# A change to a kernel

A Trainium2 kernel in raw Bass. Each change is traced through the code before it is run; then its result is given, and at the end why.

## The inputs

From the reference program:

~~~python
kernel_name = 'mk_macaron_d2_jaxref_r8_43f048'
~~~

The reference program's inputs, by name, type and shape:

~~~text
L0_attn_x: float32 [4, 512, 256]
L0_attn_Wq: float32 [256, 256]
L0_attn_bq: float32 [256]
L0_attn_Bq: float32 [16, 256]
L0_attn_Aq: float32 [256, 16]
L0_attn_Wk: float32 [256, 256]
L0_attn_bk: float32 [256]
L0_attn_Bk: float32 [16, 256]
L0_attn_Ak: float32 [256, 16]
L0_attn_Wv: float32 [256, 256]
L0_attn_bv: float32 [256]
L0_attn_Bv: float32 [16, 256]
L0_attn_Av: float32 [256, 16]
L0_attn_Wo: float32 [256, 256]
L0_attn_bo: float32 [256]
L0_attn_Bo: float32 [16, 256]
L0_attn_Ao: float32 [256, 16]
L0_ffn_W_base: float32 [256, 256]
L0_ffn_b_base: float32 [256]
L0_ffn_W_router: float32 [8, 256]
L0_ffn_A_w: float32 [8, 8, 256]
L0_ffn_B_w: float32 [8, 256, 8]
L1_attn_wq_down: float32 [256, 96]
L1_attn_q_norm_w: float32 [96]
L1_attn_wq_up: float32 [96, 2048]
L1_attn_wq_rope: float32 [96, 1024]
L1_attn_wkv_down: float32 [256, 64]
L1_attn_kv_norm_w: float32 [64]
L1_attn_wkv_up: float32 [64, 4096]
L1_attn_wk_rope: float32 [256, 64]
L1_attn_wo: float32 [2048, 256]
L1_ffn_gate_weight: float32 [32, 128, 256]
L1_ffn_up_weight: float32 [32, 128, 256]
L1_ffn_down_weight: float32 [32, 256, 128]
L1_ffn_topk_idx: int32 [2048, 4]
L1_ffn_topk_weight: float32 [2048, 4]
~~~

## The kernel

This version passes the check below. Parts that the changes do not touch are left out, as marked.

~~~python
from contextlib import ExitStack
import numpy as np
import concourse.bass as bass
from concourse import mybir
F32 = mybir.dt.float32
BF16 = mybir.dt.bfloat16
I32 = mybir.dt.int32
U32 = mybir.dt.uint32
ALU = mybir.AluOpType
ACT = mybir.ActivationFunctionType
AX = mybir.AxisListType.X
ds = bass.ds
P = 128
B, L, D = 4, 512, 256
TILES = B * L // P
TPB = L // P
KD = D // P
class Link:
    def __init__(self, eng, sem, tick=None):
        self.eng, self.sem, self.base, self.n, self.tick = eng, sem, 0, 0, tick
    def body(self, base):
        self.base, self.n = base, 0
    def __call__(self, ins):
        self.n += 1
        ins.then_inc(self.sem, 1)
        self.eng.wait_ge(self.sem, self.base + self.n)
        if self.tick is not None:
            stand(self.eng, self.tick)
# ... lines 29 to 37 stand in the diff
def row_scales(dve, link, r):
    for t in range(TILES):
        ins = dve.bn_aggr(r.mv[:, 2 * t:2 * t + 2], r.stats[:, 6 * t:6 * t + 6])
    link(ins)
    var = r.mv[:, :].rearrange("p (j c) -> p j c", c=2)[:, :, 1]
    link(dve.tensor_scalar(r.var[:, :], var, 1e-5, None, ALU.add))
    inverse_root(dve, link, r.var[:, :], r.rstd[:, :], r.tmp[:, :])
def layernorm(dve, r, b, xn, xn_ready):
    normal_rows(dve, r.x, b, r.mv, r.rstd, b * TPB, xn, xn_ready)
# ... lines 47 to 51 left out
class Rows:
    def __init__(self, ctx, nc):
# ... lines 54 to 56 left out
        self.var, self.rstd, self.tmp = sb("x_var", TILES), sb("x_rstd", TILES), sb("x_tmp", TILES)
NE, TOPK, INTER = 32, 4, 128
NC = TILES * TOPK
NBLK = 96
assert NBLK >= B * L * TOPK // P + NE - 1
class Scales:
    def __init__(self, ctx, nc, tag, cols):
        def sb(n, w):
# ... lines 65 to 77 stand in the diff
        dve.tensor_scalar(out[:, j * D:(j + 1) * D], x[:, t * D:(t + 1) * D], mv[:, 2 * (first + j):2 * (first + j) + 1],
                          rstd[:, first + j:first + j + 1], ALU.subtract, ALU.mult).then_inc(ready, 1)
def split3(pool, step, src, rest, hi, mid, lo, done):
    step(pool.tensor_copy(hi, src))
    step(pool.tensor_tensor(rest, src, hi, ALU.subtract))
    step(pool.tensor_copy(mid, rest))
    pool.tensor_tensor(lo, rest, mid, ALU.subtract).then_inc(done, 1)
# ... lines 85 to 87 left out
H, HD, HPG = 16, 16, 4
GROUPS = B * H // HPG
def first_layer(nc, block, sem_of, r, ident, ring, wt, wmain, wlora, iota, bias_qk, bias_v, bias_o, part_dram, slot, rows_dram,
                placed, early, middle, late, experts_in, weight, block_expert, dest, dest_in, table_dram, spare, first_loads,
                route_loads, row_loads, rest_loads):
    E, R = 8, 8
    NM = D + E + E * R
    Q_PART, K_PART = (0, 0, 1, 1, 0, 2), (0, 1, 0, 1, 2, 0)
    iota8, NREST = iota[:, 0:E], len(rest_loads(None, None))
    NT = len(Q_PART) * HD
    NR = 3 * HPG
    KC = NT + NR
    SLOT = H * L
# ... lines 101 to 121 stand in the diff
            out += [("ao", i - 1, k) for k in range(KD)]
        if p in TO and 0 <= g - 3 < GROUPS:
            out.append(("o", g - 3))
        if p in MX and 0 <= g - 1 < GROUPS:
            out.append(("mx", g - 1))
# ... lines 127 to 137 stand in the diff
            out.append(("v", i + 1, p - QV))
        if p == OP and 0 <= i - 1 < B:
            out += [("p", i - 1, u) for u in range(2)]
        return out
    points = [(i, p) for i in range(-2, B + 2) for p in range(PTS)]
    t_index = {key: n for n, key in enumerate(k for i, p in points for k in turn_units(i, p))}
    w_index = {key: n for n, key in enumerate(k for i, p in points for k in main_units(i, p))}
    chain = lambda n, b: b + (B if n == 2 else 0)
    with ExitStack() as ctx:
        def sb(n, shape, dt=F32):
            return ctx.enter_context(nc.sbuf_tensor(f"a0_{n}", shape, dt))
        def ps(n, cols=512):
            return ctx.enter_context(nc.psum_tensor(f"a0_{n}", [P, cols], F32))
        def sem(n):
            return sem_of(f"a0_{n}")
# ... lines 153 to 164 left out
        start, cnt, nbf, bend, off = (scratch(NE) for _ in range(5))
        cnti, past, owners, owner = scratch(NE, I32), scratch(NE), scratch(1), scratch(1, I32)
        assert free <= 3 * SLOT
        zero, place = run, dest[:, 0:NC]
# ... lines 169 to 177 left out
        xn, xT, xd = sb("xn", [P, TPB * D]), sb("xT", [P, KD * L]), sb("xd", [P, TPB * D])
        qf, rest, part = sb("qf", [P, 2 * L]), sb("rest", [P, L]), sb("part", [P, 2 * 3 * L], BF16)
        V = sb("V", [P, 3 * TPB * H * 32])
# ... lines 181 to 187 stand in the diff
        psU, psS, psW = ([ps(f"ps{n}{i}") for i in range(2)] for n in "USW")
        psO, psT = ps("psO"), ps("psT")
        (dstep, pstep, ptick, u_ready, u_free, s_ready, exp_done, pv_done, o_copied, t_ready, t_free, w_ready) = (sem(n) for n in (
            "dstep", "pstep", "ptick", "u_ready", "u_free", "s_ready", "exp_done", "pv_done", "o_copied", "t_ready",
            "t_free", "w_ready"))
        w_free = [sem(f"w_free{i}") for i in range(2)]
        (fn_ready, main_read, h_copied, gap_ready, ex_ready, h_gated, an_ready, xd_ready, o_read, biased, qf_ready, part_ready,
         mterm_ready, striped, pads_in, max_up, hid_ones) = (sem(n) for n in (
             "fn_ready", "main_read", "h_copied", "gap_ready", "ex_ready", "h_gated", "an_ready", "xd_ready", "o_read",
# ... lines 197 to 204 stand in the diff
        ab_bank = lambda n: (psU + psS)[n % 4][:, 0:D]
        def turned(eng, key):
            eng.wait_ge(t_ready, t_index[key] + 1)
# ... lines 208 to 217 left out
        def _(pe):
# ... lines 219 to 230 left out
            def side(i, p):
                for key in turn_units(i, p):
# ... lines 233 to 240 left out
                    elif kind == "x":
                        _, n, b, u = key
                        pe.wait_ge(fn_ready, TPB * chain(n, b) + 2 * u + 2)
                        turn(key, [(psT[:, (2 * j + k) * P:(2 * j + k + 1) * P],
                                    fxn[:, (2 * u + j) * D + k * P:(2 * u + j) * D + (k + 1) * P]) for j in range(2) for k in range(KD)])
                    elif kind == "h":
                        _, n, b = key
                        pe.wait_ge(h_gated, chain(n, b) + 1)
                        turn(key, [(psT[0:64, j * P:(j + 1) * P], hid[:, j * 64:(j + 1) * 64]) for j in range(TPB)])
                    elif kind == "q":
                        _, b, k = key
                        pe.wait_ge(an_ready, TPB * (b + 1))
                        turn(key, [(psT[:, j * P:(j + 1) * P], xn[:, j * D + k * P:j * D + (k + 1) * P]) for j in range(TPB)])
                    elif kind == "ao":
                        _, b, k = key
# ... lines 256 to 259 left out
                for key in main_units(i, p):
# ... lines 261 to 263 left out
                    if kind == "m":
                        _, n, b, j = key
# ... lines 266 to 269 left out
                    elif kind == "l":
                        _, n, b, c = key
# ... lines 272 to 275 left out
                    elif kind == "qk":
                        _, b, c = key
                        emptied(pe, ("q", b, KD - 1))
                        if b == 0 and c == 0:
                            pe.wait_ge(kept, 4)
# ... lines 281 to 283 left out
                    else:
                        _, b, u = key
                        emptied(pe, ("q" if kind == "v" else "ao", b, KD - 1))
                        if kind == "v" and b == 0 and u == 0:
                            pe.wait_ge(kept, 8)
# ... lines 289 to 312 left out
            def values(st):
                g, kt = st // 4, st % 4
# ... lines 315 to 320 left out
                pe.wait_ge(exp_done, 4 * st + 4)
                for c in range(HPG):
                    o = ((g // 4 % 3) * TPB + kt) * H + (g % 4) * HPG + c
                    ins = pe.matmul(psO[32 * c:32 * c + 32, :], V[:, o * 32:(o + 1) * 32],
                                    Pr[:, ((kt % 2) * 4 + c) * L:((kt % 2) * 4 + c + 1) * L],
# ... lines 326 to 328 left out
            def count():
                pe.wait_ge(hot_ready, 1)
                for q in range(CHUNKS):
                    c = slice(q * 512, (q + 1) * 512)
                    if q >= 2:
                        pe.wait_ge(drained, q - 1)
                    pe.matmul(psU[q % 2][:, :], oneb, hot[:, c], start=True, stop=True)
                    pe.matmul(psS[q % 2][:, :], lessb, hot[:, c], start=True, stop=True).then_inc(counted, 1)
            def absorb(lo, hi):
                if lo == 0:
                    pe.wait_ge(rest_in, 16 * NREST)
                    pe.wait_ge(drained, CHUNKS)
                for n in range(lo, hi):
                    k, c = ABSORB[n]
                    if n >= 4:
                        pe.wait_ge(kept, n - 3)
                    pe.matmul(ab_bank(n), lora_b[:, c * D + k * P:c * D + (k + 1) * P], lora_a[:, c * D:(c + 1) * D],
                              start=True, stop=True).then_inc(absorbed, 1)
# ... lines 347 to 355 stand in the diff
                if i == 0 and p == 0:
                    pe.wait_ge(kept, 8)
# ... lines 358 to 367 left out
        def _(act):
            for dst, src in route_loads(idx, upper, number[:, :]):
                act.dma_start(dst, src).then_inc(route_in, 16)
            def side(i, p):
                for key in turn_units(i, p):
# ... lines 373 to 383 left out
                    elif kind == "x":
                        act.copy(fxT[:, key[3] * 2 * D:(key[3] + 1) * 2 * D], psT[:, :]).then_inc(t_free, 1)
                    elif kind == "h":
                        act.copy(hidT[0:64, :], psT[0:64, :]).then_inc(t_free, 1)
                    elif kind == "q":
                        act.copy(xT[:, key[2] * L:(key[2] + 1) * L], psT[:, :]).then_inc(t_free, 1)
                    else:
                        act.activation(AOT[:, key[2] * L:(key[2] + 1) * L], psT[:, :], ACT.Identity,
                                       bias=bias_v[:, key[2]:key[2] + 1], scale=1.0).then_inc(t_free, 1)
                for key in main_units(i, p):
                    kind = key[0]
                    if kind == "m":
                        _, n, b, j = key
                        act.wait_ge(main_read, TPB * chain(n, b) + j + 1)
                        act.copy(hid[:, j * 64:(j + 1) * 64], bank(key)[:, D + E:NM]).then_inc(free_of(key), 1)
                    elif kind == "qk":
                        _, b, c = key
# ... lines 401 to 404 left out
                        act.activation(qf[:, (c % 2) * L:(c % 2 + 1) * L], bank(key)[:, :], ACT.Identity,
                                       bias=bias_qk[:, n:n + 1], scale=1.0 if c % 2 else HD ** -0.5).then_inc(free_of(key), 1)
                        released(act, key)
                        act.sem_inc(qf_ready, 1)
                    elif kind == "v":
                        _, b, u = key
                        produced(act, key)
                        if b == 0 and u == 0:
                            act.wait_ge(v_padded, 1)
                        if b >= 3:
                            act.wait_ge(pv_done, 16 * (b - 2))
# ... lines 416 to 426 stand in the diff
                        act.copy(counts[:, c], psU[q % 2][:, :])
                        act.copy(cums[:, c], psS[q % 2][:, :]).then_inc(drained, 1)
            for i, p in points:
                g, kt = 4 * i + p // 8, p // 2 % 4
                for c in (2 * (p % 2), 2 * (p % 2) + 1):
                    if live(g - 2):
                        st = 4 * (g - 2) + kt
# ... lines 434 to 439 stand in the diff
                    act.wait_ge(pv_done, 4 * (g - 2))
                    if g - 3 >= 1:
# ... lines 442 to 445 left out
        def _(dve):
            link = Link(dve, dstep)
            v3 = lambda t, c: t.rearrange("p (j c) -> p j c", c=c)
            def gate_row(n, b, j):
                key = ("m", n, b, j)
                produced(dve, key)
                ps = bank(key)
                link(dve.max(top[:, 8 * j:8 * j + 8], ps[:, D:D + E]))
# ... lines 454 to 460 stand in the diff
                link(dve.reciprocal(g1[:, :], den[:, :]))
                link(dve.tensor_tensor(g2[:, :], ex[:, :], g1[:, :], ALU.mult))
                io = iota8.unsqueeze(1).to_broadcast([P, 4, E])
                for c, out in ((0, G), (1, oh)):
# ... lines 465 to 470 stand in the diff
                link(ins)
                link(dve.tensor_tensor(G[:, :], G[:, :], oh[:, :], ALU.add))
                for j in range(TPB):
                    released(dve, ("m", n, b, j))
                hv = hid[:, :].rearrange("p (g r) -> p g r", r=R)
                dve.tensor_tensor(hv, hv, G[:, :].unsqueeze(2).to_broadcast([P, 32, R]), ALU.mult).then_inc(h_gated, 1)
# ... lines 477 to 485 left out
            def first_rows(b):
                if b == 0:
                    dve.wait_ge(first_in, 16 * len(first_loads))
                    link(row_stats(dve, r, b))
                    batch_scales(dve, link, r, b, sa)
                    normal_rows(dve, x, b, sa.mv, sa.rstd, 0, fxn, fn_ready)
                else:
                    turned(dve, ("q", b - 1, KD - 1))
                    normal_rows(dve, x, b, r.mv, r.rstd, b * TPB, fxn, fn_ready)
            def one_hot():
                dve.wait_ge(route_in, 16 * 4)
                link(dve.tensor_copy(idxf0, idx))
                dve.tensor_scalar(lessb, upper, -1.0, None, ALU.add)
                dve.tensor_tensor(ec(hot), idxf0.unsqueeze(1).to_broadcast([P, NE, NC]),
                                  iota[:, 0:NE].unsqueeze(2).to_broadcast([P, NE, NC]), ALU.is_equal).then_inc(hot_ready, 1)
            def absorb(lo, hi):
                if lo == 0:
                    dve.wait_ge(rest_in, 16 * NREST)
                    dve.tensor_scalar(bias_qk[:, 0:KD], bias_qk[:, 0:KD], HD ** -0.5, None, ALU.mult)
                for n in range(lo, hi):
                    k, c = ABSORB[n]
                    dve.wait_ge(absorbed, n + 1)
                    w = wt[:, (k * 4 + c) * D:(k * 4 + c + 1) * D]
                    dve.scalar_tensor_tensor(out=w, in0=ab_bank(n), scalar=0.5, in1=w, op0=ALU.mult, op1=ALU.add).then_inc(kept, 1)
            def places():
                dve.wait_ge(slots_ready, 1)
                dve.tensor_scalar(lowi, slot[:, :], P - 1, None, ALU.bitwise_and)
                link(dve.tensor_scalar(highi, slot[:, :], 7, None, ALU.logical_shift_right))
                dve.scalar_tensor_tensor(out=place, in0=lowi, scalar=float(NBLK), in1=highi, op0=ALU.mult,
                                         op1=ALU.add).then_inc(place_ready, 1)
            def scan():
                dve.wait_ge(drained, CHUNKS)
                dve.tensor_tensor_scan(run, one[:, 0:1].to_broadcast([P, W]), counts, 0.0, ALU.mult, ALU.add).then_inc(scanned, 1)
            def bases():
                dve.wait_ge(scanned, 1)
# ... lines 521 to 523 left out
                link(dve.tensor_scalar(cnti, cnt, float(P - 1), None, ALU.add))
                link(dve.tensor_scalar(cnti, cnti, 7, None, ALU.logical_shift_right))
                link(dve.tensor_copy(nbf, cnti))
                link(dve.tensor_tensor_scan(bend, one[:, 0:1].to_broadcast([P, NE]), nbf, 0.0, ALU.mult, ALU.add))
                link(dve.tensor_tensor(off, bend, nbf, ALU.subtract))
                dve.scalar_tensor_tensor(out=off, in0=off, scalar=float(P), in1=start, op0=ALU.mult,
                                         op1=ALU.subtract).then_inc(based, 1)
                link(dve.tensor_scalar(past, bend, iota[:, NBLK:NBLK + 1], None, ALU.is_le))
                link(dve.tensor_reduce(owners, past, AX, ALU.add))
                dve.tensor_scalar(owner, owners, float(NE - 1), None, ALU.min).then_inc(owned, 1)
# ... lines 534 to 540 left out
            def add(key, b, u):
                produced(dve, key)
                xj = x[:, (b * TPB + 2 * u) * D:(b * TPB + 2 * u + 2) * D]
                return dve.tensor_tensor(xj, bank(key)[:, :], xj, ALU.add).then_inc(free_of(key), 1)
# ... lines 545 to 551 left out
            def side(i, p):
# ... lines 553 to 555 left out
                if p in NRM and live(g - 3):
                    normalise(g - 3)
                if i == -2 and p == F1 + 1:
# ... lines 559 to 565 stand in the diff
                if i == -1 and p == QT:
                    absorb(0, 4)
                    first_rows(1)
                if i == -1 and QK < p <= QK + 4:
# ... lines 570 to 581 stand in the diff
                    if n == 2:
                        turned(dve, (("x", 1, 3, 1), ("q", 3, KD - 1), ("x", 2, 1, 1), ("x", 2, 2, 1))[b])
                    if n == 1:
# ... lines 585 to 624 stand in the diff
                    elif p == QLN:
                        turned(dve, ("x", 2, 0, 1) if b == B - 1 else ("x", 1, b, 1))
# ... lines 627 to 641 stand in the diff
            for i, p in points:
                g, kt = 4 * i + p // 8, p // 2 % 4
                for qt in (2 * (p % 2), 2 * (p % 2) + 1):
# ... lines 645 to 647 left out
                        dve.tensor_reduce(mx[g % 2][:, 4 * kt + qt:4 * kt + qt + 1], psU[n % 2][:, :], AX, ALU.max
                                          ).then_inc(u_free, 1)
                side(i, p)
# ... lines 651 to 656 stand in the diff
            pool.memset(V[:, :].rearrange("p (n c) -> p n c", c=32)[:, :, HD:HD + 1], 1.0).then_inc(v_padded, 1)
            def route(part):
                if part == 0:
                    pool.wait_ge(drained, CHUNKS)
                    pool.wait_ge(scanned, 1)
                    pool.wait_ge(based, 1)
                    step(pool.tensor_tensor(cums, cums, run, ALU.add))
                    step(pool.tensor_tensor(ec(cums), ec(cums), off.unsqueeze(2).to_broadcast([P, NE, NC]), ALU.add))
                elif part == 1:
                    step(pool.tensor_tensor(cums, cums, hot, ALU.mult))
                    n = W
                    while n > NC:
                        n //= 2
                        step(pool.tensor_tensor(cums[:, 0:n], cums[:, 0:n], cums[:, n:2 * n], ALU.add))
                else:
                    pool.tensor_copy(slot[:, :], cums[:, 0:NC]).then_inc(slots_ready, 1)
                    pool.wait_ge(slots_ready, 1)
                    pool.memset(zero, 0.0).then_inc(zeroed, 1)
            def entry(lo, hi):
                if lo == 0:
                    pool.wait_ge(table_clear, 16)
                    pool.wait_ge(place_ready, 1)
                for c in range(lo, hi):
                    scatter(pool, c, place, table_dram, number[:, c:c + 1], entered)
                pool.wait_ge(entered, 16 * hi)
            def bias(b):
                pool.wait_ge(an_ready, TPB * (b + 1))
                for j in range(TPB):
                    xj = x[:, (b * TPB + j) * D:(b * TPB + j + 1) * D]
                    pool.tensor_tensor(xj, xj, bias_o, ALU.add).then_inc(biased, 1)
                pool.wait_ge(biased, TPB * (b + 1))
            def terms(b, c):
# ... lines 689 to 693 left out
                    pool.wait_ge(part_saved[n % 2], 16 * (n // 2))
                split3(pool, step, qf[:, (c % 2) * L:(c % 2 + 1) * L], rest[:, :], part[:, o:o + L],
                       part[:, o + L:o + 2 * L], part[:, o + 2 * L:o + 3 * L], part_ready)
# ... lines 697 to 724 stand in the diff
                sp.dma_start(dst, src).then_inc(first_in, 16)
            sp.dma_start(*row_loads).then_inc(rows_in, 16)
            for dst, src in rest_loads(lora_b, lora_a):
                sp.dma_start(dst, src).then_inc(rest_in, 16)
            sp.dma_start(table_dram.rearrange("(p n) o -> p (n o)", p=P), spare).then_inc(table_clear, 16)
            sp.wait_ge(striped, 1)
            n = KS.shape[1] // (HPG * L)
            for c in range(HPG):
# ... lines 733 to 743 stand in the diff
                    for u in range(2):
                        for which in range(2):
                            sp.wait_ge(part_ready, 4 * b + 2 * u + which + 1)
# ... lines 747 to 753 left out
                        for dst, which, order in ((QS, 0, Q_PART), (KS, 1, K_PART)):
                            for t, c in enumerate(order):
                                o = (b % 2) * SLOT + u * SLOT // 2
# ... lines 757 to 770 stand in the diff
                        sp.dma_start(dst, src).then_inc(experts_in, 16)
                if i == B - 1:
# ... lines 773 to 775 left out
            sp.wait_ge(entered, 16 * NC)
# ... lines 777 to 780 left out
def picked_rows(out_dram, t):
    return out_dram[t * P * TOPK:(t + 1) * P * TOPK, :].rearrange("(p k) d -> p (k d)", k=TOPK)
def moe_stage(nc, block, sem_of, tag, r, ident, weights, weights_in, slot, half_weight, block_expert, rows_dram, placed,
# ... lines 784 to 787 left out
    NGRP = NBLK // GRP
    with ExitStack() as ctx:
        def sb(n, shape, dt=F32):
            return ctx.enter_context(nc.sbuf_tensor(f"{tag}_{n}", shape, dt))
        def ps(n):
            return [ctx.enter_context(nc.psum_tensor(f"{tag}_{n}{i}", [P, 512], F32)) for i in range(2)]
        def sem(n):
            return sem_of(f"{tag}_{n}")
        xg = sb("xg", [P, NX * GRP * D])
        xgT, sg, hm, hT, ys = sb("xgT", [P, 2 * D]), sb("sg", [P, 2 * P]), sb("hm", [P, 2 * P]), sb("hT", [P, 2 * P]), sb("ys", [P, 8 * D])
        pk = [t[:, i * TOPK * D:(i + 1) * TOPK * D] for t in (xg, ys) for i in range(2)]
        psX, psG, psH, psY = ps("psX"), ps("psG"), ps("psH"), ps("psY")
        turned, xT_ready, gu_done, sg_ready, hm_ready, h_turned, hT_ready, y_done, y_copied, added = (
            sem(n) for n in ("turned", "xT_ready", "gu_done", "sg_ready", "hm_ready",
                             "h_turned", "hT_ready", "y_done", "y_copied", "added"))
        made, kept = sem("made"), latent.kept if latent is not None else None
        block_in = [sem(f"block_in{i}") for i in range(NX)]
        saved = [sem(f"saved{i}") for i in range(NY)]
        picked = [sem(f"picked{i}") for i in range(NP)]
        @block.sync
        def _(sp):
# ... lines 809 to 815 left out
            for h in range(2):
                sp.wait_ge(placed[h], 16 * TPB * TOPK * B // 2)
# ... lines 818 to 824 left out
            for n in range(NY):
                sp.wait_ge(saved[n], 16 * (NBLK // NY))
            if result is not None:
                out, written = result
                for t in range(TILES + NP):
                    if t >= NP:
                        sp.wait_ge(added, (t - NP + 1) * TOPK)
# ... lines 832 to 837 left out
        def _(pool):
            pool.wait_ge(dest_in, 16)
            for b in range(NBLK):
# ... lines 841 to 843 left out
        def _(act):
            for b in range(NBLK + 3):
                if b < NBLK:
# ... lines 847 to 851 left out
                if 0 <= m < NBLK:
# ... lines 853 to 862 left out
            if latent is not None:
                la = latent
                for h in range(H1):
                    act.wait_ge(made, h + 1)
                    o = h * P + (DR if h % 2 == 0 else 0)
                    act.copy(la.qw[:, o:o + KVR], (psX + psG)[h % 4][0:QR, 0:KVR]).then_inc(kept, 1)
                for c in range(PAIRS):
                    act.wait_ge(made, H1 + c + 1)
                    act.copy(la.vo[:, c * D:(c + 1) * D], (psX + psG)[c % 4][:, 0:D]).then_inc(kept, 1)
                act.copy(la.identb[:, :], ident[:, :]).then_inc(kept, 1)
                act.copy(la.mask[:, :], la.maskf[:, :]).then_inc(kept, 1)
        @block.vector
        def _(dve):
            for b in range(NBLK + 1):
                if b < NBLK:
# ... lines 878 to 888 left out
            for t in range(TILES if result is not None else 0):
                xt = x[:, t * D:(t + 1) * D]
                dve.wait_ge(picked[t % NP], 16 * (t // NP + 1))
                for c in range(t * TOPK, (t + 1) * TOPK):
                    if c % TOPK:
                        dve.wait_ge(added, c)
                    dve.scalar_tensor_tensor(out=xt, in0=pk[t % NP][:, c % TOPK * D:(c % TOPK + 1) * D], scalar=half_weight[:, c:c + 1],
                                             in1=xt, op0=ALU.mult, op1=ALU.add).then_inc(added, 1)
        @block.tensor
        def _(pe):
            pe.wait_ge(weights_in[0], weights_in[1])
            expert = {}
            for b in range(-1, NBLK + 2):
                m = b + 1
                if m < NBLK:
# ... lines 904 to 912 left out
                if 0 <= b < NBLK:
                    expert[b] = pe.value_load(block_expert[0:1, b:b + 1], min_val=0, max_val=NE - 1)
# ... lines 915 to 924 left out
                if 0 <= m < NBLK:
# ... lines 926 to 937 left out
            if latent is not None:
                la = latent
                pe.wait_ge(la.loaded, 16 * len(la.loads))
                pe.wait_ge(y_copied, NBLK)
                for h in range(H1):
                    if h >= 4:
                        pe.wait_ge(kept, h - 3)
                    pe.matmul((psX + psG)[h % 4][0:QR, 0:KVR], la.qup[:, h * QR:(h + 1) * QR], la.kup[:, h * KVR:(h + 1) * KVR],
                              start=True, stop=True).then_inc(made, 1)
                for c in range(PAIRS):
                    pe.wait_ge(kept, H1 + c - 3)
# ... lines 949 to 956 left out
class Latent:
    def __init__(self, ctx, nc):
        def sb(n, shape, dt=F32):
            return ctx.enter_context(nc.sbuf_tensor(f"la_{n}", shape, dt))
# ... lines 961 to 966 left out
    def prepare(self, ctx, nc, a, loaded, kept):
# ... lines 968 to 971 left out
        self.kept = kept
def latent_stage(nc, block, sem_of, r, ident, la, slot, rows_dram, placed, spare, picks, half_weight, out_dram, reloads, experts_in):
    AT = {3: 0, 2: 512, 0: 896, 1: 1024}
    BANKS = ((3,), (2, 0), (1,))
# ... lines 976 to 984 left out
    STORES = {9: (0, 2), 10: (2, 3), 11: (3, 6), 12: (6, 9), 13: (9, 12), 14: (12, 14), 15: (14, 16)}
    x = r.x
    def side_unit(S):
        b, s = S // H1, S % H1
        if b + 1 < B:
            for kind, at in (("x", X_AT), ("d", D_AT), ("k", K_AT)):
# ... lines 991 to 999 left out
    for S in range(STEPS):
# ... lines 1001 to 1005 left out
    with ExitStack() as ctx:
        def sb(n, shape, dt=F32):
            return ctx.enter_context(nc.sbuf_tensor(f"a1_{n}", shape, dt))
        def sem(n):
            return sem_of(f"a1_{n}")
        pk = [picks[:, i * TOPK * D:(i + 1) * TOPK * D] for i in range(NP)]
        added, picked = sem("added"), [sem(f"picked{i}") for i in range(NP)]
# ... lines 1013 to 1023 left out
        ss, sv, sr, st = sb("ss", [P, 8]), sb("sv", [P, 8]), sb("sr", [P, 8]), sb("st", [P, 8])
# ... lines 1025 to 1029 left out
        xd, mv, var, rstd, tmp = sb("xd", [P, TPB * D]), sb("mv", [P, 8]), sb("var", [P, 4]), sb("rstd", [P, 4]), sb("tmp", [P, 4])
# ... lines 1031 to 1034 left out
        (dstep, pstep, u_ready, u_free, xn_ready, ss_ready, kv_ready, kn_ready, q_part, q_ready, a_done, nb_ready,
         exp_done, quotient, turned, pT_ready, v_done, o_copied, out_done, ptick, xd_ready) = (sem(n) for n in (
# ... lines 1037 to 1043 left out
        def _(pe):
# ... lines 1045 to 1155 left out
        def _(act):
# ... lines 1157 to 1204 left out
        def _(pool):
            step = Link(pool, pstep, ptick)
# ... lines 1207 to 1227 left out
            for h in range(STEPS):
                S = h - 2
                b, s = S // H1, S % H1
                if h < HEADS:
                    if S >= 1 and 1 <= (S - 1) // H1 and (S - 1) % H1 in STORES:
                        bb, hi = (S - 1) // H1 - 1, STORES[(S - 1) % H1][1]
                        pool.wait_ge(placed[bb % 2], 16 * (bb // 2 * TPB * TOPK + hi))
                    pool.wait_ge(q_part, h + 1)
                    qh, rows = q[h % 4], slice(64 * (h % 2), 64 * (h % 2) + 64)
                    pool.tensor_tensor(qh[rows, :], qh[rows, :], t2[rows, (h // 2 % 2) * L:(h // 2 % 2 + 1) * L],
                                       ALU.add).then_inc(q_ready, 1)
# ... lines 1239 to 1244 left out
            for n in range(2):
                pool.wait_ge(placed[n], 16 * TPB * TOPK * (B // 2))
        @block.sync
        def _(sp):
            for t in range(TILES):
                if t >= NP:
                    sp.wait_ge(added, (t - NP + 1) * TOPK)
                sp.dma_start(pk[t % NP], picked_rows(out_dram, t)).then_inc(picked[t % NP], 16)
            (first, first_src), (low, low_src), (high, high_src) = reloads
            sp.wait_ge(added, TILES * TOPK)
# ... lines 1255 to 1262 left out
        def _(dve):
            link = Link(dve, dstep)
            def add_rows(t):
                xt = x[:, t * D:(t + 1) * D]
                dve.wait_ge(picked[t % NP], 16 * (t // NP + 1))
                for c in range(t * TOPK, (t + 1) * TOPK):
                    if c % TOPK:
                        dve.wait_ge(added, c)
                    dve.scalar_tensor_tensor(out=xt, in0=pk[t % NP][:, c % TOPK * D:(c % TOPK + 1) * D], scalar=half_weight[:, c:c + 1],
                                             in1=xt, op0=ALU.mult, op1=ALU.add).then_inc(added, 1)
            def first_rows(b):
                dve.wait_ge(added, (b + 1) * TPB * TOPK)
# ... lines 1275 to 1312 left out
            def divide(s, k):
                dve.wait_ge(exp_done, NBK * s + k + 1)
                lo, hi = min(BANKS[k]), max(BANKS[k]) + 1
                step = max(hi - lo - 1, 1)
# ... lines 1317 to 1328 left out
            def expert_rows(b, lo, hi):
                for j in range(lo, hi):
                    t = b * TPB + j
                    dve.tensor_scalar(xd[:, j * D:(j + 1) * D], x[:, t * D:(t + 1) * D], mv[:, 2 * j:2 * j + 1],
                                      rstd[:, j:j + 1], ALU.subtract, ALU.mult).then_inc(xd_ready, 1)
            for t in range(TPB):
                add_rows(t)
            dve.wait_ge(la.kept, PREPARED)
# ... lines 1337 to 1340 left out
            for S in range(HEADS):
# ... lines 1342 to 1356 left out
                if b >= 1:
                    if s in O_AT:
# ... lines 1359 to 1361 left out
                        ins = dve.tensor_tensor(x[:, t * D:(t + 1) * D], psU[:, 0:D], x[:, t * D:(t + 1) * D],
                                                ALU.add).then_inc(u_free, 1)
# ... lines 1364 to 1368 left out
                    if s == XD_AT:
                        if b >= 2:
                            dve.wait_ge(placed[(b - 2) % 2], 16 * TPB * TOPK * ((b - 2) // 2 + 1))
                        expert_rows(b - 1, 0, TPB)
            b = B - 1
            dve.wait_ge(placed[(b - 1) % 2], 16 * TPB * TOPK * ((b - 1) // 2 + 1))
# ... lines 1375 to 1386 left out
def latent_layout(a):
# ... lines 1388 to 1401 left out
    rows = lambda t: t.reshape(TPB, P, DR // 2).transpose(1, 0, 2).reshape(P, P)
# ... lines 1403 to 1421 left out
def ffn_layout(a):
    g = lambda n: np.asarray(a["L0_ffn_" + n])
    E, R = g("A_w").shape[0:2]
# ... lines 1425 to 1434 left out
def moe_layout(a):
    g = lambda n: np.asarray(a["L1_ffn_" + n])
    half = lambda w: w.transpose(2, 0, 1).reshape(KD, P, NE, INTER)
# ... lines 1438 to 1448 left out
def program(nc, a, out):
# ... lines 1450 to 1453 left out
    with ExitStack() as ctx:
        def sb(n, shape, dt=F32):
            return ctx.enter_context(nc.sbuf_tensor(n, shape, dt))
        def sem(n):
            return ctx.enter_context(nc.semaphore(n))
# ... lines 1459 to 1461 left out
        block_expert, weight = sb("block_expert", [1, NBLK], I32), sb("weight", [P, NC])
        arena = sb("arena", [P, NE * (KD * 2 * INTER + D)])
        experts_in, latent_in, latent_kept, written, dest_in = (sem(n) for n in (
            "experts_in", "latent_in", "latent_kept", "written", "dest_in"))
        placed = [[sem(f"m{m}_placed{i}") for i in range(2)] for m in (1, 2)]
        half = arena.shape[1] // 6
# ... lines 1468 to 1473 left out
        with ExitStack() as c:
# ... lines 1475 to 1478 left out
            first_layer(
                nc, block, sem, r, ident, arena, aw, wmain, wlora, iota, bqk, bv, bo[:, :], part_dram, slot, rows_dram, placed[0],
# ... lines 1481 to 1489 left out
        moe = lambda tag, placed, loads, latent, result: moe_stage(
            nc, block, sem, tag, r, ident, arena[:, :], (experts_in, 16 * loads), slot, weight, block_expert, rows_dram, placed,
            outs_dram, dest, dest_in, latent, result)
        with ExitStack() as c:
# ... lines 1494 to 1497 left out
            latent_stage(nc, block, sem, r, ident, la, slot, rows_dram, placed[1], arena[:, 4 * half:],
# ... lines 1499 to 1514 left out
~~~

## The check

Each version is built for the chip and then run in the instruction-level simulator with its race detector on. The run must end, and the outputs must be finite and agree with the reference within bounds. A version can fail by a data race, a semaphore race, a deadlock, NaN or inf, wrong values, a read of memory that it has not written, or a refusal by the build. The simulator fills memory that was never written with NaN and refuses most reads of bytes that still belong to an earlier tile.

## Change 1, to the kernel above

~~~diff
--- before.py
+++ after.py
@@ -29,9 +29,13 @@
 def stand(eng, tick):
     eng.sem_inc(tick, 1)
 def inverse_root(dve, link, v, y, t):
+    root_guess(dve, link, v, y, t)
+    root_steps(dve, link, v, y, t, 3)
+def root_guess(dve, link, v, y, t):
     link(dve.tensor_scalar(t.bitcast(I32), v.bitcast(I32), 1, None, ALU.logical_shift_right))
     link(dve.tensor_scalar(y.bitcast(I32), t.bitcast(I32), -1.0, float(0x5F3759DF), ALU.mult, ALU.add))
-    for _ in range(3):
+def root_steps(dve, link, v, y, t, n):
+    for _ in range(n):
         link(dve.scalar_tensor_tensor(out=t, in0=y, scalar=-0.5, in1=y, op0=ALU.mult, op1=ALU.mult))
         link(dve.tensor_tensor(t, t, v, ALU.mult))
         link(dve.scalar_tensor_tensor(out=y, in0=t, scalar=1.5, in1=y, op0=ALU.add, op1=ALU.mult))
@@ -65,13 +69,19 @@
             return ctx.enter_context(nc.sbuf_tensor(f"{tag}_{n}", [P, w], F32))
         self.mv, self.var, self.rstd, self.tmp = sb("mv", 2 * cols), sb("var", cols), sb("rstd", cols), sb("tmp", cols)
 def batch_scales(dve, link, r, b, sc):
+    scales_begin(dve, link, r, b, sc)
+    scales_end(dve, link, sc)
+def scales_end(dve, link, sc):
+    root_steps(dve, link, sc.var[:, :], sc.rstd[:, :], sc.tmp[:, :], 2)
+def scales_begin(dve, link, r, b, sc):
     for j in range(TPB):
         t = b * TPB + j
         ins = dve.bn_aggr(sc.mv[:, 2 * j:2 * j + 2], r.stats[:, 6 * t:6 * t + 6])
     link(ins)
     var = sc.mv[:, :].rearrange("p (j c) -> p j c", c=2)[:, :, 1]
     link(dve.tensor_scalar(sc.var[:, :], var, 1e-5, None, ALU.add))
-    inverse_root(dve, link, sc.var[:, :], sc.rstd[:, :], sc.tmp[:, :])
+    root_guess(dve, link, sc.var[:, :], sc.rstd[:, :], sc.tmp[:, :])
+    root_steps(dve, link, sc.var[:, :], sc.rstd[:, :], sc.tmp[:, :], 1)
 def normal_rows(dve, x, b, mv, rstd, first, out, ready):
     for j in range(TPB):
         t = b * TPB + j
@@ -101,21 +111,22 @@
     PTS = 32
     x = r.x
     TO, NRM, SPLIT, MX = (1, 9, 17, 25), (2, 10, 18, 26), 0, (4, 12, 20, 28)
-    F1, F2 = 7, 25
-    QSC, QLN, QT, QK, QV = 0, 1, 2, 3, 7
-    AT, OP, OA, OST, OSC = 19, 20, 21, 23, 24
+    F1, F2 = 20, 33
+    TX, GM, GAP, GA, GB, TH, LM, LA, ST, SB, SE, XD = 1, (2, 3, 4, 5), 6, 7, 8, 9, 10, 11, {1: 12, 2: 13}, 14, 16, 18
+    QSC, QLN, QT, QK, QV = (7, 11), 13, 14, 15, 17
+    AT, OP, OA, OST, OSC = 19, 20, 21, 23, (29, 30)
     def ffn_at(i, p, step):
-        for n, at, b in ((1, F1, i + 2), (2, F2, i - 1), (2, F2 - PTS, i - 2)):
-            if p == at + step and 0 <= b < B:
+        for n, at, b in ((1, F1, i + 2), (1, F1 - PTS, i + 1), (2, F2 - PTS, i - 2)):
+            if p == at + (step[n] if isinstance(step, dict) else step) and 0 <= b < B:
                 return n, b
         return None
     def turn_units(i, p):
         g = 4 * i + p // 8
         out = []
-        if ffn_at(i, p, 1):
-            out += [("x",) + ffn_at(i, p, 1) + (u,) for u in range(2)]
-        if ffn_at(i, p, 7):
-            out.append(("h",) + ffn_at(i, p, 7))
+        if ffn_at(i, p, TX):
+            out += [("x",) + ffn_at(i, p, TX) + (u,) for u in range(2)]
+        if ffn_at(i, p, TH):
+            out.append(("h",) + ffn_at(i, p, TH))
         if p == QT and 0 <= i + 1 < B:
             out += [("q", i + 1, k) for k in range(KD)]
         if p == AT and 0 <= i - 1 < B:
@@ -127,11 +138,11 @@
         return out
     def main_units(i, p):
         out = []
-        for step, js in ((2, (0, 1)), (3, (2,)), (4, (3,))):
+        for j, step in enumerate(GM):
             if ffn_at(i, p, step):
-                out += [("m",) + ffn_at(i, p, step) + (j,) for j in js]
-        if ffn_at(i, p, 8):
-            out += [("l",) + ffn_at(i, p, 8) + (c,) for c in range(2)]
+                out.append(("m",) + ffn_at(i, p, step) + (j,))
+        if ffn_at(i, p, LM):
+            out += [("l",) + ffn_at(i, p, LM) + (c,) for c in range(2)]
         if QK <= p < QK + 4 and 0 <= i + 1 < B:
             out.append(("qk", i + 1, p - QK))
         if QV <= p < QV + 2 and 0 <= i + 1 < B:
@@ -181,7 +192,8 @@
         Pr = sb("P", [P, 2 * HPG * L])
         mx = [sb(f"mx{i}", [P, 16]) for i in range(2)]
         mrest, mterm, identb = sb("mrest", [P, 16]), sb("mterm", [P, TPB * NR], BF16), sb("identb", [P, P], BF16)
-        stripes = Pr[0:3, 0:4 * L].bitcast(BF16)[:, 0:7 * L]
+        stripes, blank = Pr[0:3, 0:4 * L].bitcast(BF16)[:, 0:7 * L], Pr[:, 4 * L:8 * L]
+        blanked, wiped = sem("blanked"), [sem(f"wiped{i}") for i in range(2)]
         Osb, AO, rec = sb("Osb", [P, L]), sb("AO", [P, TPB * D]), sb("rec", [P, 16])
         sa, s2, sd = (Scales(ctx, nc, f"a0_s{n}", TPB) for n in ("a", "2", "d"))
         AOT, fxn = xT, xn
@@ -197,8 +209,8 @@
              "biased", "qf_ready", "part_ready", "mterm_ready", "striped", "pads_in", "max_up", "hid_ones"))
         part_saved, terms_in = ([sem(f"{n}{i}") for i in range(2)] for n in ("part_saved", "terms_in"))
         (first_in, route_in, rest_in, v_padded, hot_ready, counted, drained, scanned, based, absorbed, kept, zeroed,
-         rows_clear, owned, owner_in, rows_in, slots_ready, place_ready, table_clear, entered) = (sem(n) for n in ("first_in", "route_in", "rest_in", "v_padded", "hot_ready", "counted", "drained",
-                                         "scanned", "based", "absorbed", "kept", "zeroed", "rows_clear",
+         owned, owner_in, rows_in, slots_ready, place_ready, table_clear, entered) = (sem(n) for n in ("first_in", "route_in", "rest_in", "v_padded", "hot_ready", "counted", "drained",
+                                         "scanned", "based", "absorbed", "kept", "zeroed",
                                          "owned", "owner_in", "rows_in", "slots_ready", "place_ready",
                                          "table_clear", "entered"))
         ABSORB = [(k, c) for c in range(4) for k in range(KD)]
@@ -347,9 +359,9 @@
             pe.wait_ge(first_in, 16 * len(first_loads))
             pe.wait_ge(hid_ones, 1)
             for i, p in points:
-                if i == -2 and p == F1 + 5:
+                if i == -2 and p == F1 + GAP:
                     count()
-                if i == -2 and p == F1 + 9:
+                if i == -2 and p == F1 + LA:
                     absorb(0, 4)
                 if i == -1 and p == QK + 2:
                     absorb(4, 8)
@@ -416,11 +428,11 @@
                         o = ((b % 3) * TPB + 2 * u) * H * 32
                         act.copy(V[:, o:o + 2 * H * 32].rearrange("p (j c) -> p j c", c=32)[:, :, 0:HD],
                                  bank(key)[:, :].rearrange("p (j c) -> p j c", c=HD)).then_inc(free_of(key), 1)
-                if ffn_at(i, p, 5):
-                    k = chain(*ffn_at(i, p, 5))
+                if ffn_at(i, p, GAP):
+                    k = chain(*ffn_at(i, p, GAP))
                     act.wait_ge(gap_ready, k + 1)
                     act.activation(ex[:, :], gap[:, :], ACT.Exp).then_inc(ex_ready, 1)
-                if i == -2 and p == F1 + 5:
+                if i == -2 and p == F1 + GAP:
                     for q in range(CHUNKS):
                         act.wait_ge(counted, q + 1)
                         c = slice(q * 512, (q + 1) * 512)
@@ -434,6 +446,8 @@
                         act.wait_ge(s_ready, 4 * st + c + 1)
                         if st >= 2 and c == 0:
                             act.wait_ge(pv_done, st - 1)
+                        if st == 0 and c == 0:
+                            act.wait_ge(wiped[0], 16 * 6)
                         o = ((kt % 2) * 4 + c) * L
                         act.activation(Pr[:, o:o + L], psS[c % 2][:, :], ACT.Exp).then_inc(exp_done, 1)
                 if p % 8 == 0 and live(g - 3):
@@ -454,7 +468,7 @@
                 xj = x[:, (b * TPB + j) * D:(b * TPB + j + 1) * D]
                 dve.scalar_tensor_tensor(out=xj, in0=ps[:, 0:D], scalar=0.5, in1=xj, op0=ALU.mult, op1=ALU.add)
                 dve.max_index(topi[:, 8 * j:8 * j + 8], top[:, 8 * j:8 * j + 8], ps[:, D:D + E]).then_inc(main_read, 1)
-            def gates(n, b):
+            def gates_begin(n, b):
                 k = chain(n, b)
                 dve.wait_ge(ex_ready, k + 1)
                 link(dve.tensor_scalar(den[:, :], ex[:, :], 1.0, None, ALU.add))
@@ -465,6 +479,7 @@
                     ic = v3(idxf[:, :], 8)[:, :, c:c + 1].to_broadcast([P, 4, E])
                     ins = dve.tensor_tensor(v3(out[:, :], 8), io, ic, ALU.is_equal)
                 link(ins)
+            def gates_end(n, b):
                 for gt, out in ((g1, G), (g2, oh)):
                     gc = gt[:, :].unsqueeze(2).to_broadcast([P, 4, E])
                     ins = dve.tensor_tensor(v3(out[:, :], 8), v3(out[:, :], 8), gc, ALU.mult)
@@ -559,7 +574,7 @@
                     dve.tensor_scalar(wlora[64:65, :], wlora[64:65, :], 0.5, None, ALU.mult)
                     one_hot()
                     dve.tensor_copy(identb[:, :], ident[:, :])
-                if i == -2 and p == F1 + 7:
+                if i == -2 and p == F1 + TH:
                     dve.wait_ge(rows_in, 16)
                     for late_batch in range(1, B):
                         row_stats(dve, r, late_batch)
@@ -570,12 +585,12 @@
                     terms(p - QK - 1)
                 if i == -1 and p == QK + 2:
                     absorb(4, 8)
-                if i == -1 and p == F1 + 7:
+                if i == -1 and p == F1 + TH:
                     scan()
-                if i == -1 and p == F1 + 12:
+                if i == 0 and p == 0:
                     dve.tensor_scalar(weight[:, :], weight[:, :], 0.5, None, ALU.mult)
                     bases()
-                if i == 1 and p == 0:
+                if i == 1 and p == 3:
                     places()
                 if ffn_at(i, p, 0) and ffn_at(i, p, 0) != (1, 1):
                     n, b = ffn_at(i, p, 0)
@@ -585,40 +600,45 @@
                         first_rows(b)
                     else:
                         normal_rows(dve, x, b, s2.mv, s2.rstd, 0, fxn, fn_ready)
-                for step, js in ((2, (0, 1)), (3, (2,)), (4, (3,))):
+                for j, step in enumerate(GM):
                     if ffn_at(i, p, step):
-                        for j in js:
-                            gate_row(*ffn_at(i, p, step), j)
-                if ffn_at(i, p, 5):
-                    n, b = ffn_at(i, p, 5)
+                        gate_row(*ffn_at(i, p, step), j)
+                if ffn_at(i, p, GAP):
+                    n, b = ffn_at(i, p, GAP)
                     dve.wait_ge(main_read, TPB * (chain(n, b) + 1))
                     link(dve.tensor_tensor(gap[:, :], v3(top[:, :], 8)[:, :, 1], v3(top[:, :], 8)[:, :, 0], ALU.subtract))
                     dve.sem_inc(gap_ready, 1)
                     link(dve.tensor_copy(idxf[:, :], topi[:, :]))
-                if ffn_at(i, p, 6):
-                    gates(*ffn_at(i, p, 6))
-                if ffn_at(i, p, 9):
-                    n, b = ffn_at(i, p, 9)
+                if ffn_at(i, p, GA):
+                    gates_begin(*ffn_at(i, p, GA))
+                if ffn_at(i, p, GB):
+                    gates_end(*ffn_at(i, p, GB))
+                if ffn_at(i, p, LA):
+                    n, b = ffn_at(i, p, LA)
                     for c in range(2):
                         add(("l", n, b, c), b, c)
-                if ffn_at(i, p, 10):
-                    n, b = ffn_at(i, p, 10)
+                if ffn_at(i, p, ST):
+                    n, b = ffn_at(i, p, ST)
                     for c in range(2):
                         released(dve, ("l", n, b, c))
                     link(row_stats(dve, r, b))
-                if ffn_at(i, p, 11) and ffn_at(i, p, 11)[0] == 2:
-                    batch_scales(dve, link, r, ffn_at(i, p, 11)[1], sd)
-                if ffn_at(i, p, 12) and ffn_at(i, p, 12)[0] == 2:
-                    b = ffn_at(i, p, 12)[1]
+                if ffn_at(i, p, SB) and ffn_at(i, p, SB)[0] == 2:
+                    scales_begin(dve, link, r, ffn_at(i, p, SB)[1], sd)
+                if ffn_at(i, p, SE) and ffn_at(i, p, SE)[0] == 2:
+                    scales_end(dve, link, sd)
+                if ffn_at(i, p, XD) and ffn_at(i, p, XD)[0] == 2:
+                    b = ffn_at(i, p, XD)[1]
                     if b >= 1:
                         dve.wait_ge(placed[(b - 1) % 2], 16 * TPB * TOPK * ((b - 1) // 2 + 1))
                     normal_rows(dve, x, b, sd.mv, sd.rstd, 0, xd, xd_ready)
                 b = i + 1
                 if 0 <= b < B:
-                    if p == QSC and b == 0:
+                    if p == QSC[0] and b == 0:
                         row_scales(dve, link, r)
-                    elif p == QSC:
-                        batch_scales(dve, link, r, b, sa)
+                    elif p == QSC[0]:
+                        scales_begin(dve, link, r, b, sa)
+                    elif p == QSC[1] and b >= 1:
+                        scales_end(dve, link, sa)
                     if p == QLN and b == 0:
                         turned(dve, ("x", 1, b, 1))
                         normal_rows(dve, x, b, r.mv, r.rstd, 0, xn, an_ready)
@@ -627,15 +647,18 @@
                         normal_rows(dve, x, b, sa.mv, sa.rstd, 0, xn, an_ready)
                 b = i - 1
                 if 0 <= b < B:
-                    if p in (OA, OA + 1):
+                    if p == OA:
                         dve.wait_ge(biased, TPB * (b + 1))
-                        add(("p", b, p - OA), b, p - OA)
+                        for u in range(2):
+                            add(("p", b, u), b, u)
                     if p == OST:
                         for u in range(2):
                             released(dve, ("p", b, u))
                         link(row_stats(dve, r, b))
-                    if p == OSC:
-                        batch_scales(dve, link, r, b, s2)
+                    if p == OSC[0]:
+                        scales_begin(dve, link, r, b, s2)
+                    if p == OSC[1]:
+                        scales_end(dve, link, s2)
             dve.memset(oneb, 1.0)
             dve.memset(one, 1.0)
             dve.memset(hidT[64:65, :], 1.0).then_inc(hid_ones, 1)
@@ -651,6 +674,7 @@
         @block.gpsimd
         def _(pool):
             step = Link(pool, pstep, ptick)
+            pool.memset(blank, 0.0).then_inc(blanked, 1)
             step(pool.memset(stripes, 0.0))
             pool.memset(stripes[:, 3 * L:4 * L], -1.0).then_inc(striped, 1)
             step(pool.memset(V[:, :], 0.0))
@@ -697,28 +721,30 @@
                 pool.wait_ge(part_ready, n + 1)
             def rows(b, lo, hi):
                 if b == 0 and lo == 0:
-                    pool.wait_ge(rows_clear, 16 * 12)
+                    for n in range(2):
+                        pool.wait_ge(wiped[n], 16 * 6)
                 for n in range(lo, hi):
                     j = n // TOPK
                     pool.wait_ge(xd_ready, b * TPB + j + 1)
                     scatter(pool, b * TPB * TOPK + n, slot, rows_dram, xd[:, j * D:(j + 1) * D], placed[b % 2])
                 if b < B - 1 or hi == TPB * TOPK:
                     pool.wait_ge(placed[b % 2], 16 * (b // 2 * TPB * TOPK + hi))
-            for i in range(-2, B + 2):
+            for i in range(0, B + 2):
                 b = i + 1
-                if 1 <= b < B:
+                if i == 0:
+                    pool.wait_ge(rest_in, 16 * NREST)
+                if i < B:
+                    bias(i)
+                if i == 0:
+                    for part_of in range(3):
+                        route(part_of)
+                if 1 <= i <= 3:
+                    entry((0, 22, 43)[i - 1], (22, 43, 64)[i - 1])
+                if b < B:
                     for c in range(4):
                         terms(b, c)
-                for q, lo, hi in ((0, 0, 4), (1, 4, 10), (2, 10, 16)):
-                    if 0 <= i - 2 < B:
-                        rows(i - 2, lo, hi)
-                    if i == 0:
-                        route(q)
-                    if i in (1, 2, 3):
-                        n = 22 + 21 * (i - 2)
-                        entry(n + 7 * q if i > 1 else (0, 8, 15)[q], n + 7 * q + 7 if i > 1 else (8, 15, 22)[q])
-                    if q == 0 and 0 <= i < B:
-                        bias(i)
+                if 0 <= i - 2 < B:
+                    rows(i - 2, 0, TPB * TOPK)
         @block.sync
         def _(sp):
             for dst, src in first_loads:
@@ -733,11 +759,13 @@
                 sp.dma_start(KS[NT + 3 * c:NT + 3 * c + 3, :].rearrange("r (n q) -> r n q", q=HPG * L),
                              stripes[:, (3 - c) * L:(7 - c) * L].unsqueeze(1).to_broadcast([3, n, HPG * L])
                              ).then_inc(pads_in, 16)
-            def clear(lo, hi):
-                w = zero.shape[1]
+            def clear(half, source):
+                w = source.shape[1]
                 rows = rows_dram.rearrange("(p j) d -> p (j d)", p=P)
-                for n in range(lo, hi):
-                    sp.dma_start(rows[:, n * w:(n + 1) * w], zero).then_inc(rows_clear, 16)
+                for n in range(6 * half, 6 * half + 6):
+                    sp.dma_start(rows[:, n * w:(n + 1) * w], source).then_inc(wiped[half], 16)
+            sp.wait_ge(blanked, 1)
+            clear(0, blank)
             for i in range(-2, B + 2):
                 b = i + 1
                 if 0 <= b < B:
@@ -757,14 +785,14 @@
                                 sp.dma_start(dst[HD * t:HD * t + HD, o:o + SLOT // 2].rearrange("d (h q) -> d h q", q=L),
                                              part_dram[b, which, c, u * P:(u + 1) * P, :].rearrange("(h d) q -> d h q", d=HD)
                                              ).then_inc(terms_in[u], 16)
-                if i in (0, 1):
-                    if i == 0:
-                        sp.wait_ge(owned, 1)
-                        sp.dma_start(block_expert[0:1, :], owner[0:NBLK, 0:1]).then_inc(owner_in, 16)
-                        sp.wait_ge(zeroed, 1)
-                    clear(6 * i, 6 * i + 6)
+                if i == 0:
+                    sp.wait_ge(owned, 1)
+                    sp.dma_start(block_expert[0:1, :], owner[0:NBLK, 0:1]).then_inc(owner_in, 16)
+                    sp.wait_ge(zeroed, 1)
+                    clear(1, zero)
                 if i == 2:
-                    sp.wait_ge(rows_clear, 16 * 12)
+                    for n in range(2):
+                        sp.wait_ge(wiped[n], 16 * 6)
                     sp.wait_ge(owner_in, 16)
                     sp.wait_ge(place_ready, 1)
                     for dst, src in early:
~~~

### Trace

1. Hunks in diff order:
- `inverse_root` becomes `root_guess` plus `root_steps(...,3)`.
- `batch_scales` becomes `scales_begin` (guess, 1 step) and `scales_end` (2 steps), over `sc.mv/var/rstd/tmp`.
- Schedule constants change, `ffn_at` accepts a dict, and `turn_units`/`main_units` move. This reorders units on `psT` and `psW`.
- `blank = Pr[:, 4L:8L]` and semaphores `blanked`, `wiped0/1` are added; `rows_clear` goes.
- PE: `count`, `absorb` points move.
- ACT: the `GAP` point moves, and a `wiped[0]` wait is added at `st == 0`.
- DVE: `gates` is split; late stats, `scan`, `bases`, `places` and the FFN steps move; `QSC`/`OSC` are split; both `p` adds sit at `OA`.
- Pool: `memset(blank)` is added, the `wiped` wait replaces `rows_clear`, and the loop is reordered with a new `rest_in` wait.
- SP: `clear(half, source)`; one half is issued before the loop, the other at i=0.

2. Root arithmetic: 1+2 = 3 steps, as before. `scales_begin` ends with its guess and step linked, and `scales_end` reads the same `var`, `rstd`, `tmp`.
- `sa` runs at p=7, 11 and is read at 13.
- `s2` runs at (b+1, 29), (b+1, 30) and is read at (b+2, 1).
- `sd` runs at 15, 17 and is read at 19.
No second user of one set falls between begin and read: `first_rows(0)` uses `sa` at (-2,20) only.

3. FFN points. n=1: batch b starts at (b-2,20); transposes at 21, m at 22..25, gap 26, gates 27 and 28, h 29, l 30, add 31, and stats at step 12, which is p=-12+12=0 of (b-1). n=2: batch b starts at (b+2,1); x 2, m 3..6, gap 7, gates 8 and 9, h 10, l 11, add 12, stats 14, SB 15, SE 17, XD 19. The last one is (5,19), and `points` runs to i=5. No step gives both n=1 and n=2 at one point. The tuple has 12 names and 12 values.

4. Is `fxn`/`xn` (one buffer) overwritten early?
- n=2 b=0 at (2,1) follows x(1,3) at (1,21); the wait names ("x",1,3,1).
- b=1 at (3,1) follows q(3) at (2,14), and the wait names it.
- b=2 and b=3 follow x(2,1) and x(2,2), also named.
- `QLN` at (i,13) waits for ("x",1,b,1), transposed at (i-1,21), or for b=3 ("x",2,0,1) at (2,2).
- `first_rows(1)` at (-1,14) waits for q(0), which PE turns at (-1,14) after `an_ready` from p=13.
- b=2 and 3 at (0,20), (1,20) wait for q(1), q(2).
Each wait still names the latest reader.

5. Is `xT`/`AOT` shared too closely, now that v is at 17, 18 and ao at 19? ACT writes `AOT` after `t_ready` of the ao transpose, which PE issues after v. The Trainium skill's TensorE page states that matmuls start and complete in program order, so the reads of `xT` are over. The same argument covers `hidT` and `fxT`.

6. Statistics. Stats for batches 1 to 3 are taken at (-2,29); batch 0's second ones at (-1,0); `row_scales` at (-1,7) reads both. `first_rows(1)` at (-1,14) reads `r.mv`/`r.rstd` afterwards. Batch 1's restat at (0,0) comes before `scales_begin` at (0,7). Order holds on one queue, with the links.

7. `psW`, two banks. Sequence in one i: m 3..6, l,l 11, qk 15, 16, then qk+v at 17 and 18, p,p 20, m 22..25, l,l 30. Units freed by a later DVE point are l (add one point later) and p (add at 21). The next users are qk at 15, m at 22 and m at 3 of the next i, so no PE wait depends on a DVE action behind it. qk and v are freed by ACT in their own point.

8. At (-1,17), PE runs `absorb(4, 8)`, then qk c=2, then v u=0 with `wait_ge(kept, 8)`. Does this close on itself? DVE at (-1,17) first does `terms(1)`, needing qk c=1 from p=16, then absorbs 4..7; n=4 in PE needs `kept` 1, given at (-1,14). `kept` reaches 8 without anything PE issues later. No cycle.

9. `count` at (-2,26): PE waits for `drained` from ACT, which waits for `gap_ready`, which needs m from p=25. All are earlier on PE. `absorb(0,4)` at (-2,31) needs `drained` 4 and reuses `psU`/`psS` before scores begin.

10. `psT`: DVE normalises at TO+1. x at 2 follows o at 1, and h at 10 follows o at 9. The old order had x at 26 after o at 25. The PE lines that place `side` among the score matmuls are left out; DVE needs nothing newer from PE inside `normalise` in the printed lines. mx now precedes x (20, 21) and h (28, 29) directly; its consumer lines are left out.

11. `blank`: `stripes` takes fp32 columns 0 to 3.5L of `Pr`; `blank` starts at 4L, so they are disjoint. Pool zeroes it and increments `blanked`; SP waits for 1, then starts 6 DMAs of 2048 columns. `rows_dram` gives 12288*256/128 = 24576 = 12*2048 columns, and `zero` is W=2048 wide too, so halves 0..5 and 6..11 match.
First `Pr` write: st=0, c=0, at (0,16). ACT waits for `wiped[0]` 96, the full count of six DMAs, so it also precedes the `blank` half written at st=1. Pool scatters and the `early` loads wait for both sums of 96. Does SP's new prefix hang? It waits only for `striped` and `blanked`, early Pool instructions.

12. `zero` is `run`: Pool clears it after `based` and `slots_ready`, then SP reads it after `zeroed`. DVE's reads of `run` precede `based`. `early` at i=2 waits for both `wiped`, for `owner_in` and for `place_ready`.

13. Pool order. i=0: `rest_in`, `bias(0)`, route (needs `based` from (0,0)), terms(1) (qf from (0,15)). SP at i=0 waits for part of batch 1 and then for `zeroed`, which Pool gave before terms. i=1: entry 0..22 needs `place_ready` at (1,3), whose `slots_ready` came at Pool i=0. Entries cover 0-22, 22-43, 43-64. rows(i-2) needs xd at (i,19); DVE there waits for rows(i-3), done in Pool iteration i-1. ACT's qf reuse at (i,17) needs Pool terms, placed before rows(i-2), so no loop forms. OA at (i,21) needs bias(i-1), issued in iteration i-1.

14. `bias(i)` writes x of batch i after `an_ready` 4(i+1); DVE's next access to those rows is OA, after `biased`. Safe.

15. Buffers between `gates_begin` and `gates_end` (`G`, `oh`, `g1`, `g2`, `idxf`) have no other printed writer at p=8..9 or 27..28. `hid` is rewritten only after ACT has met h's `t_ready`.

16. Weighing: buffers, counts and cross-engine order close. The riskiest new access is the DMA read of `blank` inside `Pr`, closed by `act.wait_ge(wiped[0], 16 * 6)`. What remains is the unseen handling of `psT` for mx and the semaphore total. The forecast is that the version passes.

Verdict before the run: it passes the check (chance of passing: 80 in 100).

### Result

The version passed the check. It also gave the right result on a Trainium2 chip.

## Why change 1 passed

A near version failed with a data race:

~~~text
RaceCondition: Single-core race (core 0)
READ(bo) without proper synchronization with prior op WRITE(bo) that updates a0_rest_in to 96, but this READ only waited on a0_rest_in >= 0. The prior op is SDMA packets on HWDGE queue of SP (qSPDynamicHW) engines 0,1,2,3,4,5,6,7,8,9,10,11,12,13,14,15 (#11 on engine 0).
Prior Instruction I-5701 :  SP DMACopy out=[dt.float32@bo_set:[[256, 128], [1, 256]]] in=[dt.float32@in_at_bias_o_set:[[256, 128], [1, 256]]] queue=qSPDynamicHW mode=Copy oob_is_err=True cce_op=AluOpType.bypass single_packet=False ant_dge_precooked=True  update:S[a0_rest_in]+=16
[cut]
~~~

From that version to this one:

~~~diff
--- before.py
+++ after.py
@@ -732,4 +732,6 @@
             for i in range(0, B + 2):
                 b = i + 1
+                if i == 0:
+                    pool.wait_ge(rest_in, 16 * NREST)
                 if i < B:
                     bias(i)
~~~

The place most easily broken is Pool's first read of `bo`. `bias` adds `bias_o`, which is `bo`, and its own wait is only `an_ready`. In the kernel before the change, `bias(0)` came after `route(0)`. That part waits for `based`, which DVE raises in `bases()`, after `absorb(0, 4)` has run `dve.wait_ge(rest_in, 16 * NREST)`. The wait on `based` therefore carried the load's completion to Pool.

The change puts `bias(0)` first in Pool's loop. `an_ready` 4 comes from DVE at point (-1,13), and DVE's `rest_in` wait comes at (-1,14). PE's `rest_in` wait at (-2,31) does not help, because nothing DVE waits for up to (-1,13) follows it. Nothing then orders the load of `bo` before the read.

The near version ran in that form. The message names the pair: the SP DMA writing `bo`, which takes `a0_rest_in` to 96, and a read that waited only for >= 0. The added `pool.wait_ge(rest_in, 16 * NREST)` closes it. 96 is six increments of 16, so the load of `bo` is the sixth on that semaphore, and the wait for `16 * NREST` covers every load of `rest_loads`; the Trainium skill's DMA page says data has landed only at the full increment. The deciding rule, that a read which nothing else orders after the load needs a wait reaching the load's full count, comes from the message and that page.

The trace in hindsight. The forecast was right. Steps 13 and 14 decided the spot but not the reason. Step 13 lists `rest_in` ahead of `bias(0)` without saying what it guards, and step 14 closes `bias` on the rows of `x` alone, never asking who loads `bias_o`. Step 16 names `blank` as the riskiest access; that wait is sound, but the near failure was elsewhere. Step 12's claim that DVE's reads of `run` precede `based` rests partly on left-out lines, and step 10 left the `psT` consumers open. The pass settles, for the simulator, the `psT` order and the semaphore total; the chip run gave the right result too.

To carry over. When a block moves ahead of another on one engine's queue, list the waits it used to inherit, and check each operand it reads, loaded constants included, for a wait that reaches that load's full count.
